# A change to a kernel

A Trainium2 kernel in Tile for eight cores. Each change is traced through the code before it is run; then its result is given, and at the end why.

## The inputs

From the reference program:

~~~python
kernel_name = 'mk_conv_seq_d1_conv_nchw128_aab832'
_drawn_inputs = setup_float32
def setup_float32(seed: int = 0):
    np.random.seed(seed)
    _w = jnp.asarray
    def _rec_inputs():
        import jax
        import jax.numpy as jnp
        _gk = jax.random.key(0)
        x = -0.0002928 + 1 * jax.random.normal(jax.random.fold_in(_gk, 1), (8, 128, 64, 64), jnp.float32)
        return x
    x = _rec_inputs()
    def _L0_conv_setup():
        import math
        import jax, jax.numpy as jnp
        import numpy as np
        def _unfold(x, kh, kw, dh, dw, ph, pw):
            n, c, h, w = x.shape
            xp = jnp.pad(x, ((0, 0), (0, 0), (ph, ph), (pw, pw)))
            patches = jnp.stack([xp[:, :, i * dh:i * dh + h, j * dw:j * dw + w] for i in range(kh) for j in range(kw)], axis=2)
            return patches
        key = jax.random.key(0)
        k1, k2, k3, k4 = jax.random.split(key, 4)
        n, c, h, w = (8, 128, 64, 64)
        x = jax.random.normal(k1, (n, c, h, w), dtype=jnp.float32)
        p1_w = 0.1 * jax.random.normal(k2, (1, c, h, 1), dtype=jnp.float32)
        p7_w = jax.random.normal(k3, (c, c), dtype=jnp.float32) / np.sqrt(c)
        p10_w = jax.random.normal(k4, (c * 21, c // 4), dtype=jnp.float32) / np.sqrt(c // 4)
        return {'x': x, 'p1_w': p1_w, 'p7_w': p7_w, 'p10_w': p10_w}
    _L0_conv_all = _L0_conv_setup()
    _L0_conv_in = {k: v for k, v in _L0_conv_all.items() if k in ('p1_w', 'p7_w', 'p10_w', )}
    del _L0_conv_all
    return {
        "x": x,
        "L0_conv_p1_w": _L0_conv_in["p1_w"],
        "L0_conv_p7_w": _L0_conv_in["p7_w"],
        "L0_conv_p10_w": _L0_conv_in["p10_w"],
    }
def setup_float32(seed=0):
    import zlib
    import numpy as np
    out = dict(_drawn_inputs(seed))
    spreads = {}
    factors = {}
    for name, (base, spread) in spreads.items():
        noise = np.random.default_rng([zlib.crc32(name.encode()), seed]).standard_normal(out[name].shape)
        drawn = base * np.exp(spread * noise) if base else spread * noise
        out[name] = jnp.asarray(drawn.astype(out[name].dtype))
    for name, factor in factors.items():
        out[name] = (out[name] * factor).astype(out[name].dtype)
    return out
def setup_inputs():
    return {k: jnp.asarray(v).astype(jnp.bfloat16) for k, v in setup_float32(0).items()}
~~~

## The kernel

This version passes the check below.

~~~python
import contextlib
import math
import numpy as np
import concourse.bass as bass
from concourse import mybir
from concourse.libnrt import (
    PhysicalAddress,
    get_dma_mask_from_physical,
    logical_to_physical_core_id,
)
G = 4
S = G
R = 64 // G
NEL = R * 64
H = NEL // 2
WINDOW = 5
SAMPLE = (1, 2, 3, 0)
BF = mybir.dt.bfloat16
F32 = mybir.dt.float32
ALU = mybir.AluOpType
ACTF = mybir.ActivationFunctionType
ENG = mybir.EngineType
def input_shard_spec():
    return {
        "x": ("core_b", None, None, None),
        "L0_conv_p1_w": (None, None, ("core_a", "hbm"), None),
    }
def _team(r):
    return (r >> 1) & 1
def _q(r):
    return ((r >> 2) << 1) | (r & 1)
def _peer(arm, rank):
    lg = arm.logical - arm.logical % 8 + rank
    ph = logical_to_physical_core_id(lg, arm.node_id_4 & 1, trn_type="TRN2")
    return PhysicalAddress.from_phys(ph), get_dma_mask_from_physical(arm.pa.phys, ph)
def _pick(mask, n):
    out, k = 0, 0
    for e in range(16):
        if mask >> e & 1 and k < n:
            out |= 1 << e
            k += 1
    assert k == n
    return out
def kernel(tc, ins, outs):
    nc = tc.nc
    x = ins["x"]
    p1 = ins["L0_conv_p1_w"]
    p7 = ins["L0_conv_p7_w"]
    p10 = ins["L0_conv_p10_w"]
    of = outs[0].rearrange("n c h w -> n c (h w)")
    xf = x.rearrange("n c h w -> n c (h w)")
    xfl = x.rearrange("n c h w -> (n c h w)")
    scale = 1.0 / 64.0 / math.sqrt(128 * 21)
    CHW = 4096
    IMG = 128 * CHW
    with contextlib.ExitStack() as st:
        pool = st.enter_context(tc.sbuf_pool(name="const", bufs=1))
        work = st.enter_context(tc.sbuf_pool(name="work", bufs=2))
        psU = st.enter_context(tc.psum_pool(name="psU", bufs=2))
        psT = st.enter_context(tc.psum_pool(name="psT", bufs=2))
        psA = st.enter_context(tc.psum_pool(name="psA", bufs=1))
        psO = st.enter_context(tc.psum_pool(name="psO", bufs=3))
        def tiles(nm, shape, n=S):
            return [pool.tile(shape, BF, name=f"{nm}{i}") for i in range(n)]
        evn = tiles("evn", [128, 2, H])
        ev0 = [tiles(f"ev0_{s}_", [128, 2, H], 2) for s in range(S)]
        ev1 = [tiles(f"ev1_{s}_", [128, 3, H], 2) for s in range(S)]
        eve = tiles("eve", [128, 2, H])
        mine = tiles("mine", [128, 2, H])
        exch = tiles("exch", [128, 4, 128])
        rel = tiles("rel", [128, 2, H])
        X = tiles("X", [128, 4, R, 64])
        Xf = [t.rearrange("p g r w -> p g (r w)") for t in X]
        xn = tiles("xn", [128, R, 64])
        xnf = [t.rearrange("p r w -> p (r w)") for t in xn]
        rp = tiles("rp", [128, R, 76])
        t1 = tiles("t1_", [128, R, 64])
        t2 = tiles("t2_", [128, R, 64])
        t12 = tiles("t12_", [128, R, 64])
        Wsb = pool.tile([128, 4, 7, 32], BF, name="Wsb")
        zz = pool.tile([128, 512], BF, name="zz")
        dm = pool.tile([1, 2], BF, name="dm")
        msk = pool.tile([96, 2], F32, name="msk")
        ident = pool.tile([128, 128], BF, name="ident")
        p1s = pool.tile([128, R], BF, name="p1s")
        p7s = pool.tile([128, 128], BF, name="p7s")
        p7T = pool.tile([128, 128], BF, name="p7T")
        p1b = pool.tile([128, R, 64], BF, name="p1b")
        tab = np.ones((8, 96, 2), np.float32)
        for r in range(8):
            if _q(r) == 0:
                tab[r, 0:96:3, 0] = 0
            if _q(r) == G - 1:
                tab[r, 2:96:3, 1] = 0
        tabt = nc.inline_tensor(tab)
        idt = nc.inline_tensor(np.eye(128, dtype=np.float32))
        st.enter_context(tc.manual_schedule())
        nc.scalar.dma_start(
            out=Wsb[0:96].rearrange("p g j o -> p g (j o)"),
            in_=p10.rearrange("(g p j) o -> p g (j o)", g=4, p=96),
        )
        pid_s = nc.sync.partition_id()
        pid_a = nc.scalar.partition_id()
        pid_p = nc.gpsimd.partition_id()
        is0 = pid_s == 0
        not0 = pid_s != 0
        off_s = ((pid_s // 4) * 2 + pid_s % 2) * NEL
        off_a = ((pid_a // 4) * 2 + pid_a % 2) * NEL
        off_p = ((pid_p // 4) * 2 + pid_p % 2) * NEL
        def dyn(off, n, ap):
            v = xfl[bass.ds(off, n)]
            return bass.AP(tensor=v.tensor, offset=v.offset, ap=ap)
        def ldx(eng, off, s, t, lo, n, **kw):
            return eng.dma_start(
                **kw,
                out=Xf[s][t:96:3, :, lo : lo + n],
                in_=dyn(off + (SAMPLE[s] * IMG + lo + 64 * (t - 1)), n, [[CHW, 32], [32 * CHW, 4], [1, n]]),
            )
        def ldrow(s, t, lo, off, **kw):
            return nc.sync.dma_start(
                **kw,
                out=Xf[s][t:96:3, :, lo : lo + 64],
                in_=dyn(off + SAMPLE[s] * IMG, 64, [[CHW, 32], [32 * CHW, 4], [1, 64]]),
            )
        def ldn(eng, off, s):
            return eng.dma_start(
                out=xnf[s][:], in_=dyn(off + SAMPLE[s] * IMG, NEL, [[CHW, 128], [1, NEL]])
            )
        def ldx_stage(s, lo=0, hi=9, **kw):
            l = [lambda: ldx(nc.sync, off_s, s, 1, 0, NEL), lambda: ldn(nc.sync, off_s, s)]
            if SAMPLE[s] == 0:
                l.append(lambda: ldx(nc.sync, off_s, s, 0, 64, NEL - 64, **kw))
            else:
                l.append(lambda: ldx(nc.sync, off_s, s, 0, 0, NEL, **kw))
            if SAMPLE[s] == S - 1:
                l.append(lambda: ldx(nc.sync, off_s, s, 2, 0, NEL - 64, **kw))
                l.append(lambda: ldrow(s, 2, NEL - 64, (off_s + NEL) % CHW, **kw))
            else:
                l.append(lambda: ldx(nc.sync, off_s, s, 2, 0, NEL, **kw))
            if s == 1:
                l.append(l.pop(1))
            if SAMPLE[s] == 0:
                l.append(lambda: ldrow(s, 0, 0, (off_s + (CHW - 64)) % CHW, **kw))
            return [f() for f in l[lo:hi]]
        nc.vector.memset(zz[:], 0.0)
        nc.vector.memset(dm[:], 0.0)
        nc.vector.memset(Wsb[96:128].bitcast(F32), 0.0)
        nc.vector.memset(X[0][96:128].bitcast(F32), 0.0)
        ldx(nc.gpsimd, off_p, 0, 2, 0, H)
        nc.gpsimd.dma_start(out=msk[:], in_=tabt[bass.ds(pid_p, 1)].rearrange("a p b -> (a p) b"))
        ldx(nc.sync, off_s, 0, 0, 0, H)
        ldx(nc.scalar, off_a, 0, 1, 0, H)
        ldx(nc.sync, off_s, 0, 0, H, H)
        nc.scalar.activation(out=dm[:], in_=dm[:], func=ACTF.Relu)
        ldx(nc.sync, off_s, 0, 2, H, H)
        ldx(nc.sync, off_s, 0, 1, H, H)
        ldn(nc.sync, off_s, 0)
        ldx_stage(1)
        ldx_stage(2, 0, 3)
        nc.gpsimd.dma_start(out=p1s[:], in_=p1.rearrange("a c h b -> (a c) (h b)"))
        nc.gpsimd.dma_start(out=ident[:], in_=idt[:])
        nc.gpsimd.dma_start(out=p7s[:], in_=p7[:])
        for n in range(9):
            pw = psO.tile([128, 512], F32, name="po", tag="po")
            nc.tensor.matmul(pw[:], zz[:, 0:128], zz[:], start=True, stop=True)
        flat = [t[:] for l in ev0 + ev1 + [evn, eve] for t in l] + [t[:, 0:3] for t in exch] + [t[:] for t in rel[1:]]
        cc = st.enter_context(
            tc.collective(replica_groups=[list(range(8))], shared_outs=flat, sems=6 * S + 5)
        )
        semA = cc.sems[0:S]
        semK = [[cc.sems[S + 2 * s + k] for k in range(2)] for s in range(S)]
        sx = list(cc.sems[3 * S :])
        semN = [[sx.pop()] * 2 for s in range(S - 1)] + [[sx.pop(), sx.pop()]]
        semR = [None] + [sx.pop() for s in range(1, S)]
        semP = [[semK[0][0], sx.pop()]] + [[sx.pop(), semK[1][1]]] + [[sx.pop(), sx.pop()] for s in range(2, S)]
        semE = [semK[0][1]] + [sx.pop() for s in range(1, S - 1)] + [semK[S - 1][1]]
        loc = sx.pop()
        assert not sx
        for s in range(S):
            nc.gpsimd.memset(rp[s][:, :, 0:6], 0.0)
            nc.gpsimd.memset(rp[s][:, :, 70:76], 0.0)
        nc.gpsimd.memset(X[1][96:128].bitcast(F32), 0.0)
        nc.gpsimd.memset(X[2][96:128].bitcast(F32), 0.0)
        def mask(s, e):
            r = 0 if e == 0 else R - 1
            v = X[s][0:96, :, r, :]
            nc.vector.tensor_scalar(v, v, msk[:, e : e + 1], None, ALU.mult)
        def mk_t1(s):
            (nc.gpsimd if s > 1 else nc.vector).tensor_tensor(t1[s][:], xn[s][:], p1b[:], ALU.mult)
        def mk_t2(s):
            nc.gpsimd.tensor_tensor(t2[s][:], xn[s][:], t1[s][:], ALU.add)
        def relu(s):
            nc.scalar.activation(out=rp[s][:, :, 6:70], in_=xn[s][:], func=ACTF.Relu)
        ORD = [3, 0, 1, 2, 4, 5, 6]
        def conv(s, k, pU, n0, n1, r0=0, r1=8):
            for n in range(n0, n1):
                j = ORD[n]
                dx = j - 3
                lo, hi = max(0, -dx), min(64, 64 - dx)
                for g in range(4):
                    nc.tensor.matmul(
                        pU[32 * g : 32 * g + 32, r0:r1, lo:hi],
                        Wsb[:, g, j, :],
                        X[s][:, g, 8 * k + r0 : 8 * k + r1, lo + dx : hi + dx],
                        start=(n == 0),
                        stop=(n == 6),
                        tile_position=(0, 32 * g),
                    )
        def convh(s, k, h, dve=False):
            return convr(s, k, 4 * h, 4 * h + 4, dve)
        def convr(s, k, r0, r1, dve=False):
            pU = psU.tile([128, 8, 64], F32, name="pU", tag="pU")
            conv(s, k, pU, 0, 7, r0, r1)
            U = work.tile([128, 384], BF, name="U", tag="U", bufs=4)
            n = 64 * (r1 - r0)
            (nc.vector.tensor_copy if dve else nc.scalar.copy)(
                U[:, 0:n], pU[:, r0:r1].rearrange("p r w -> p (r w)")
            )
            return U[:, 0:n]
        def t1trans(s, b0=0, b1=8, ps=psT):
            tag = "tp" if ps is psT else "po"
            tT = ps.tile([128, 8, 128], BF, name=tag, tag=tag)
            f = t1[s].rearrange("p r w -> p (r w)")
            for b in range(b0, b1):
                nc.tensor.transpose(tT[:, b - b0, :], f[:, 128 * b : 128 * b + 128], ident[:])
            return tT
        def t1evac(tT, n=8):
            t1T = work.tile([128, 8, 128], BF, name="t1T", tag="t1T")
            nc.scalar.copy(t1T[:, 0:n], tT[:, 0:n])
            return t1T
        def utrans(Us, dve=False):
            uT = psT.tile([128, 8, 128], BF, name="tp", tag="tp")
            blocks = [U[:, c : c + 128] for U in Us for c in range(0, U.shape[-1], 128)]
            n = len(blocks)
            for b in range(n):
                nc.tensor.transpose(uT[:, b, :], blocks[b], ident[:])
            UT = work.tile([128, 4, 128], BF, name="UT", tag="UT", bufs=3)
            (nc.vector.tensor_copy if dve else nc.scalar.copy)(UT[:, 0:n], uT[:, 0:n, :])
            return UT
        def amm(k, pA, UT, t1T, first, last, b0=0, b1=4):
            for b in range(b0, b1):
                i = nc.tensor.matmul(
                    pA[:], UT[:, b - b0, :], t1T[:, 4 * k + b, :],
                    start=(first and b == 0), stop=(last and b == 3),
                )
            return i
        def taps_a(s):
            rs = rp[s]
            a = work.tile([128, R, 68], BF, name="a", tag="a")
            nc.vector.tensor_tensor(a[:], rs[:, :, 0:68], rs[:, :, 6:74], ALU.add)
            return a
        def taps_m(s, a):
            b = work.tile([128, R, 64], BF, name="b", tag="b")
            nc.vector.tensor_tensor(b[:], a[:, :, 0:64], rp[s][:, :, 12:76], ALU.add)
            return b
        def taps_c(a, b):
            c = work.tile([128, R, 64], BF, name="c", tag="c")
            nc.vector.tensor_tensor(c[:], b[:], a[:, :, 3:67], ALU.add)
            return c
        def taps_b(s, a):
            return taps_c(a, taps_m(s, a))
        def qmm(s, k, c):
            r = slice(8 * k, 8 * k + 8)
            pQ = psO.tile([128, 8, 64], F32, name="po", tag="po")
            nc.tensor.matmul(pQ[:], p7T[:], c[:, r], start=True, stop=True)
            return pQ
        def qt12(s, k, pQ):
            r = slice(8 * k, 8 * k + 8)
            nc.vector.scalar_tensor_tensor(t12[s][:, r], pQ[:], -0.2, xn[s][:, r], ALU.mult, ALU.add)
        def parts(s, k):
            return 2 if s == S - 1 and k == 0 else 1
        def slot(s, k, r):
            if r == 1:
                return evn[s][:, k], semN[s][k]
            if r == 7:
                return eve[s][:, k], semE[s]
            if _team(r):
                return ev1[s][k][:, _q(r)], semK[s][k]
            return ev0[s][k][:, _q(r) - 2], semP[s][k]
        def arrivals(arm, s):
            need = {}
            for k in range(2):
                for r in range(1, 8):
                    sem = slot(s, k, r)[1]
                    t = evn[s] if r == 1 else eve[s] if r == 7 else (ev1 if _team(r) else ev0)[s][k]
                    via, n = (5, 1) if r == 7 and s else (r, parts(s, k))
                    e = need.setdefault(sem, [0, []])
                    e[0] += n * _peer(arm, via)[1].bit_count()
                    ap = t[:, k] if r == 1 else t[:]
                    if r == 1 or t not in e[2:]:
                        e[1].append(ap)
                        e.append(t)
            for sem, e in need.items():
                cc.wait_inc(sem, e[0], acquire=e[1])
        def relay(arm, s):
            if arm.logical % 8 != 5:
                return
            pa, mask_ = _peer(arm, 0)
            cc.wait_inc(semR[s], 16 * (parts(s, 0) + parts(s, 1)), acquire=[rel[s][:]])
            for k in range(2):
                cc.remote_dma(
                    eve[s][:, k], rel[s][:, k], remote_sem=semE[s], pid=pa.pnc, routing_id=pa.rid,
                    dma_engine_mask=mask_, local_sem=loc,
                )
        def send_a(s, pA):
            nc.scalar.mul(exch[s][:, 3], pA[:], scale)
            for arm in tc.SwitchCoreId([ENG.Pool], n=256):
                r = arm.logical % 8
                transfers = []
                used = 0
                for d, flip in ((1, 4), (2, 5), (3, 1)):
                    pa, mask_ = _peer(arm, r ^ flip)
                    m = _pick(mask_ & ~used, 4)
                    used |= m
                    transfers.append(
                        bass.RemoteDMATransfer(
                            dma_engine_mask=m,
                            srcs=[exch[s][:, 3]],
                            dsts=[bass.Dst(exch[s][:, d - 1, :], rid=pa.rid, pnc=pa.pnc, write_sem=semA[s].sem)],
                        )
                    )
                cc.remote_dma_fused(transfers, local_sem=loc)
                if s > 1:
                    relay(arm, s - 1)
            cc.wait_inc(semA[s], 12, acquire=[exch[s][:, 0:3]])
        def suma(s):
            V = work.tile([128, 2, 128], BF, name="V", tag="V")
            AT = work.tile([128, 128], BF, name="AT", tag="AT")
            nc.vector.tensor_tensor(V[:], exch[s][:, 0:2], exch[s][:, 2:4], ALU.add)
            nc.vector.tensor_tensor(AT[:], V[:, 0], V[:, 1], ALU.add)
            return AT
        stores = []
        def after(d, on):
            tc.add_manual_dep(
                d.ins, on.ins.name,
                mybir.DependencyInfo(mybir.DependencyClass.Sync, mybir.DependencyReason.DATA),
                reason="exchange first",
            )
        def store(out_ap, in_ap):
            d = nc.sync.dma_start(out=out_ap, in_=in_ap, cond=is0)
            if WINDOW <= len(stores) < 8 * S - 6:
                tc.add_manual_dep(
                    d.ins, stores[-WINDOW].ins.name,
                    mybir.DependencyInfo(mybir.DependencyClass.Sync, mybir.DependencyReason.DATA),
                    reason="store window",
                )
            stores.append(d)
            return d
        def orows(n, q0, nq, k):
            return of[n].rearrange("c (q k f) -> c q k f", q=4, k=2)[:, q0 : q0 + nq, k, :]
        def quarter(i):
            if i < 2:
                return psO.tile([128, 8, 64], F32, name="po", tag="po")
            return psU.tile([128, 8, 64], F32, name="pU", tag="pU")
        def summed(s, i, pO, slots):
            for j in slots:
                nc.tensor.matmul(
                    pO[:, 0:4], exch[s][:, j], t2[s][:, 4 * i : 4 * i + 4], start=(j == 3), stop=(j == 2)
                )
        def top(s, r0, r1, pO):
            nc.vector.tensor_tensor(
                mine[s].rearrange("p k (r w) -> p (k r) w", w=64)[:, r0:r1], pO, t12[s][:, r0:r1], ALU.max
            )
        def fin_last(s):
            pOs = [quarter(i) for i in range(4)]
            for i in range(4):
                summed(s, i, pOs[i], [3])
            for i in range(4):
                summed(s, i, pOs[i], [0, 1, 2])
            top(s, 0, 4, pOs[0][:, 0:4])
            ship(s, 0, 0)
            top(s, 4, 8, pOs[1][:, 0:4])
            ship(s, 0, 1)
            top(s, 8, 12, pOs[2][:, 0:4])
            top(s, 12, 16, pOs[3][:, 0:4])
            ship(s, 1, 0)
        def fin(s, k, AT):
            pO = psO.tile([128, 8, 64], F32, name="po", tag="po")
            nc.tensor.matmul(pO[:], AT[:], t2[s][:, 8 * k : 8 * k + 8], start=True, stop=True)
            top(s, 8 * k, 8 * k + 8, pO[:])
            ship(s, k, 0)
        def ship(s, k, p):
            f = H // parts(s, k)
            cut = slice(f * p, f * p + f)
            for arm in tc.SwitchCoreId([ENG.Pool], n=256):
                r_ = arm.logical % 8
                if r_ == 0:
                    if k == 0 and p == 0:
                        arrivals(arm, s)
                    continue
                if r_ == 7 and s:
                    to, dst, sem = 5, rel[s][:, k], semR[s]
                else:
                    to = 0
                    dst, sem = slot(s, k, r_)
                pa, mask_ = _peer(arm, to)
                cc.remote_dma(
                    dst[:, cut], mine[s][:, k, cut], remote_sem=sem, pid=pa.pnc, routing_id=pa.rid,
                    dma_engine_mask=mask_, local_sem=loc,
                )
        def relay_and_drain():
            for arm in tc.SwitchCoreId([ENG.Pool], n=256):
                r_ = arm.logical % 8
                pa, mask_ = _peer(arm, 0)
                b0, b5 = mask_.bit_count(), _peer(arm, 5)[1].bit_count() if r_ == 7 else 0
                msgs = [parts(s, 0) + parts(s, 1) for s in range(S)]
                nl = msgs[0] * b0 + sum(msgs[1:]) * (b5 if r_ == 7 else b0)
                if r_ == 5:
                    nl += 2 * (S - 1) * b0
                relay(arm, S - 1)
                cc.wait_inc(
                    loc, 12 * S + (nl if r_ else 0), block_collective=True,
                    acquire_for_writing=[t[:, 3] for t in exch]
                    + ([t[:] for t in mine] if r_ else [])
                    + ([t[:] for t in rel[1:]] if r_ == 5 else []),
                )
        def late(s):
            return s < S - 2
        def put_a(s):
            n0 = SAMPLE[s]
            store(of[n0][:, 0:H], mine[s][:, 0])
            if s == S - 1:
                store(of[n0][:, NEL : NEL + H], evn[s][:, 0])
                store(of[n0][:, H:NEL], mine[s][:, 1])
                store(of[n0][:, NEL + H : 2 * NEL], evn[s][:, 1])
            else:
                store(of[n0][:, H:NEL], mine[s][:, 1])
                store(of[n0][:, NEL : 2 * NEL], evn[s].rearrange("c k f -> c (k f)"))
            if s == 1:
                store(orows(n0, 2, 1, 0), ev0[s][0][:, 0:1])
            if not late(s):
                store(orows(n0, 2, 2, 0), ev0[s][0][:])
        def put_b(s, ex=None):
            n0, n1 = SAMPLE[s], S + SAMPLE[s]
            if late(s):
                d = store(orows(n0, 2 + s, 2 - s, 0), ev0[s][0][:, s:2])
                store(orows(n1, 0, 3, 0), ev1[s][0][:])
            else:
                d = store(orows(n1, 0, 3, 0), ev1[s][0][:])
            if ex is not None:
                after(d, ex)
            if s == 0:
                ldx_stage(3, 2, 9, cond=not0)
            store(orows(n0, 2, 2, 1), ev0[s][1][:])
            store(orows(n1, 0, 3, 1), ev1[s][1][:])
            store(of[n1][:, 3 * NEL :], eve[s].rearrange("c k f -> c (k f)"))
        mask(0, 0)
        nc.vector.tensor_copy(p1b[:], p1s[:].unsqueeze(2).to_broadcast([128, R, 64]))
        mask(0, 1)
        mk_t1(0)
        nc.vector.tensor_scalar(rp[0][:, :, 6:70], xn[0][:], 0.0, None, ALU.max)
        def psa():
            return psA.tile([128, 128], F32, name="pA", tag="pA")
        mk_t2(0)
        pA = psa()
        U0 = [convh(0, 0, 1), convh(0, 0, 0)][::-1]
        Ua = convh(0, 1, 0)
        UT0 = utrans(U0)
        Ub = convh(0, 1, 1, dve=True)
        t1Ta = t1evac(t1trans(0, 0, 4, psO), 4)
        UTa = utrans([Ua], dve=True)
        t1Tb = t1evac(t1trans(0, 4, 8, psO), 4)
        UTb = utrans([Ub], dve=True)
        mask(1, 0)
        mask(1, 1)
        amm(0, pA, UT0, t1Ta, True, False)
        amm(0, pA, UTa, t1Tb, False, False, 0, 2)
        pi = amm(0, pA, UTb, t1Tb, False, True, 2, 4)
        send_a(0, pA)
        for d in ldx_stage(2, 3, 4) + ldx_stage(3, 0, 2) + ldx_stage(2, 4, 9) + ldx_stage(3, 2, 9, cond=is0):
            tc.add_manual_dep(
                d.ins, pi.ins.name,
                mybir.DependencyInfo(mybir.DependencyClass.Sync, mybir.DependencyReason.DATA),
                reason="pace loads",
            )
        c = taps_b(0, taps_a(0))
        mk_t1(1)
        pt = psT.tile([128, 8, 128], BF, name="tp", tag="tp")
        nc.tensor.transpose(pt[:, 0, :], p7s[:], ident[:])
        nc.scalar.copy(p7T[:], pt[:, 0, :])
        relu(1)
        nc.gpsimd.memset(X[3][96:128].bitcast(F32), 0.0)
        mk_t1(2)
        mk_t2(1)
        for s in range(1, S):
            last = s == S - 1
            pA = psa()
            U0 = [convh(s, 0, 0), convh(s, 0, 1)]
            if s == 1:
                pQ = [qmm(0, k, c) for k in range(2)]
                t1T = t1evac(t1trans(1))
            if not last:
                relu(s + 1)
            if s == 1:
                AT = suma(0)
                qt12(0, 0, pQ[0])
                qt12(0, 1, pQ[1])
                UT0 = utrans(U0)
                fin(0, 0, AT)
                fin(0, 1, AT)
            else:
                AT = suma(s - 1)
                fin(s - 1, 0, AT)
                fin(s - 1, 1, AT)
                UT0 = utrans(U0)
            put_a(s - 1)
            if last:
                a = taps_a(s)
                b = taps_m(s, a)
            else:
                c = taps_b(s, taps_a(s))
                mask(s + 1, 0)
                mask(s + 1, 1)
            e = 6 if last else 4
            Ua = convr(s, 1, 0, e)
            Ub = convr(s, 1, e, 8)
            if last:
                amm(0, pA, UT0, t1T, True, False, 0, 2)
            UTa = utrans([Ua], dve=last)
            if last:
                c = taps_c(a, b)
            else:
                amm(0, pA, UT0, t1T, True, False)
            UTb = utrans([Ub])
            if last:
                amm(0, pA, UT0[:, 2:4], t1T, False, False, 2, 4)
            if not last:
                tTn = t1trans(s + 1, 0, 8, psO)
            amm(1, pA, UTa, t1T, False, False, 0, e // 2)
            pi = amm(1, pA, UTb, t1T, False, True, e // 2, 4)
            send_a(s, pA)
            put_b(s - 1, pi)
            qt12(s, 0, qmm(s, 0, c))
            qt12(s, 1, qmm(s, 1, c))
            if not last:
                t1T = t1evac(tTn)
                if s == 1:
                    mk_t1(3)
                mk_t2(s + 1)
        fin_last(S - 1)
        put_a(S - 1)
        put_b(S - 1)
        relay_and_drain()
~~~

## The check

Each version is built for the chip and then run in the instruction-level simulator with its race detector on. The run must end, and the outputs must be finite and agree with the reference within bounds. A version can fail by a data race, a semaphore race, a deadlock, NaN or inf, wrong values, a read of memory that it has not written, or a refusal by the build. The simulator fills memory that was never written with NaN and refuses most reads of bytes that still belong to an earlier tile. Tile gives a tile its slot at its first write; tiles of one tag take their slots in the order in which the code first writes them, while other ready work may be reordered; a deadlock over slots is found when the kernel is built. The race detector takes semaphore waits and drains, with what follows from them, as order. Queue order serves between TensorE's matmuls and transposes, except in the row-tile case below; on another engine it does not order a compute instruction's write after an earlier compute instruction's read, whatever the distance. It also counts as data races, when nothing orders them, two engines on one PSUM bank and 32-partition quadrant, reads included; two matmuls from different row tiles of one tiling mode into one bank and quadrant; and two Pool instructions in which different Q7 cores both read or both write the same 16 partitions, the cores being counted from each operand's start partition. A wait on an engine's compute instruction covers its earlier compute instructions. Most reads of SBUF or PSUM bytes last written under another tensor's name are refused, padding included.

## Change 1, to the kernel above

~~~diff
--- before.py
+++ after.py
@@ -165,13 +165,13 @@
             nc.tensor.matmul(pw[:], zz[:, 0:128], zz[:], start=True, stop=True)
         flat = [t[:] for l in ev0 + ev1 + [evn, eve] for t in l] + [t[:, 0:3] for t in exch] + [t[:] for t in rel[1:]]
         cc = st.enter_context(
-            tc.collective(replica_groups=[list(range(8))], shared_outs=flat, sems=6 * S + 5)
+            tc.collective(replica_groups=[list(range(8))], shared_outs=flat, sems=5 * S + 6)
         )
         semA = cc.sems[0:S]
         semK = [[cc.sems[S + 2 * s + k] for k in range(2)] for s in range(S)]
         sx = list(cc.sems[3 * S :])
         semN = [[sx.pop()] * 2 for s in range(S - 1)] + [[sx.pop(), sx.pop()]]
-        semR = [None] + [sx.pop() for s in range(1, S)]
+        semR = [None] + [semN[s][0] for s in range(1, S)]
         semP = [[semK[0][0], sx.pop()]] + [[sx.pop(), semK[1][1]]] + [[sx.pop(), sx.pop()] for s in range(2, S)]
         semE = [semK[0][1]] + [sx.pop() for s in range(1, S - 1)] + [semK[S - 1][1]]
         loc = sx.pop()
~~~

### Trace

1. The diff, hunk by hunk. The collective's count changes from `sems=6 * S + 5` to `sems=5 * S + 6`. The `semR` entries for s = 1..3 stop popping from `sx` and become `semN[s][0]`. No buffer, PSUM bank, pool tag, shape or data index is altered. Because three pops vanish, `semP`, `semE[1..2]` and `loc` get other indices in `cc.sems`.

2. Is the count right? S = 4, so the old count is 29 and the new one 26. `semA` takes cc.sems[0:4] and `semK` takes 4..11 (S + 2s + k runs from 4 to 11). `sx` is cc.sems[12:], 14 entries. The pops are: `semN` three singles plus two for the last s = 5; `semR` 0; `semP` 1 + 1 + 2 + 2 = 6; `semE` `range(1, S - 1)` = 2; `loc` 1. The total is 14, so `assert not sx` holds and no pop meets an empty list. `semN` is built on the line before `semR`, so the name exists.

3. Which semaphores are distinct after the shift? Each pop yields a new entry, and `sx` starts at index 12, beyond `semA` and `semK`. `loc` is the last pop and shares with nothing. The only new alias is `semR[s]` with `semN[s][0]`.

4. Who increments `semN[s]`, and where? `slot` returns it only for `r == 1`. In `ship`, rank 1 takes the else branch, `to = 0`, so the increments land on core 0. For s = 1, 2 both k use one semaphore; for s = 3, k = 0 and k = 1 have separate ones.

5. Who increments `semR[s]`? `if r_ == 7 and s: to, dst, sem = 5, rel[s][:, k], semR[s]` sends from rank 7 to rank 5. The increments land on core 5. The Trainium skill states 256 hardware semaphores per NeuronCore, so one index on core 0 and the same index on core 5 are two counters.

6. Can any increment reach the wrong copy? On core 0, rank 7's own sends go to core 5 when s > 0; its data reaches core 0 through `relay` with `remote_sem=semE[s]`, not `semR`. For s = 0, rank 7 uses `slot(0, k, 7)`, which gives `semE[0]`; `semR[0]` is None and `relay` is never called with 0, since `if s > 1: relay(arm, s - 1)` starts at 1. On core 5, rank 1 never sends to 5 in `ship`. Core 5's copy therefore receives rank 7's messages only, and core 0's copy rank 1's only.

7. Are the wait values still met? Core 5: s = 1, `16 * (1 + 1)` = 32 against two messages; s = 2 the same; s = 3, `parts(3, 0)` = 2 and `parts(3, 1)` = 1, so 48 against three sends, all on `semN[3][0]`. Core 0 in `arrivals`: for s = 1 the key `semN[1][0]` collects k = 0 and k = 1 from r = 1, two messages; for s = 3 `semN[3][0]` collects two parts and `semN[3][1]` one. These sums are unchanged.

8. Does one core wait on the shared index twice? Rank 0 waits in `arrivals`, and `relay` returns at once unless `arm.logical % 8` is 5. Rank 5 never enters `arrivals`, which stands under `if r_ == 0`. Each core thus makes one wait on the index.

9. Could `wait_inc` add amounts over arms of a switch, making core 5 expect core 0's count too? The inside of `cc.wait_inc` is not printed. `relay_and_drain` waits on `loc` with different `nl` in different arms, and the arms are separate per-core programs; the printed lines give no cross-arm sum.

10. Does acquisition still name the right bytes? Rank 5 acquires `rel[s][:]`; rank 0 acquires `evn[s]` and the rest. Key identity in `need` is by semaphore, and `semR` is never a key there, so no `ap` list mixes. `rel[1:]` stays in `flat`.

11. Does earlier s overlap a later one? Index s differs for each sample, so a sample-2 message from rank 7 cannot meet the sample-1 wait.

12. Weighing: the riskiest new access is the counter shared between rank 1's arrivals and rank 7's relay input. The differing destinations, `to = 0` against `to, dst, sem = 5`, close it, with one waiter per core. The residual doubt is the unseen bookkeeping of `wait_inc` across arms. The forecast is a pass.

Verdict before the run: it passes the check (chance of passing: 86 in 100).

### Result

The version failed with a semaphore race.

~~~text
concourse.bass_interp.WorkerRaceCondition: Worker process crashed during simulation: 6 (exit code 1)
Worker 6 raised bass_rust.SemaphoreRace: core 7 (I-1824) increments semaphore 125:collective_24_88 from 32 to 48 and is ordered neither after SP (I-17623)'s wait for it >= 32 nor after Pool (I-7032) (incremented it to 32), which that wait counted: on hardware it may land first and be what that wait saw instead.
~~~

## Trying a fix

Core 7 adds 16 to a semaphore standing at 32, unordered with SP's wait for 32 and the Pool increment that reached 32. With `s` nonzero core 7 ships only to core 5, on `semR[s]`, now `semN[s][0]`. In `ship`, arm 0 announces 32 there for `evn[s]`; core 5's arm announces nothing, so the join pads core 5 by 32. `put_a` reads `evn[s]` and waits for 32 on every core. Rank 7's messages come on top, declared only later in `relay`. The `semR` line set this off, for s = 1, 2 and 3. Core 5 can announce rank 7's count in the same switch, equal to core 0's. For s = 3, 48 against 32 would differ, so each half uses `semN[3][k]`. That keeps 26 semaphores.

~~~diff
--- before.py
+++ after.py
@@ -172,5 +172,5 @@
         sx = list(cc.sems[3 * S :])
         semN = [[sx.pop()] * 2 for s in range(S - 1)] + [[sx.pop(), sx.pop()]]
-        semR = [None] + [semN[s][0] for s in range(1, S)]
+        semR = [None] + [semN[s] for s in range(1, S)]
         semP = [[semK[0][0], sx.pop()]] + [[sx.pop(), semK[1][1]]] + [[sx.pop(), sx.pop()] for s in range(2, S)]
         semE = [semK[0][1]] + [sx.pop() for s in range(1, S - 1)] + [semK[S - 1][1]]
@@ -293,9 +293,14 @@
             for sem, e in need.items():
                 cc.wait_inc(sem, e[0], acquire=e[1])
+        def inbound(s):
+            if s < S - 1:
+                cc.wait_inc(semR[s][0], 16 * (parts(s, 0) + parts(s, 1)), acquire=[rel[s][:]])
+            else:
+                for k in range(2):
+                    cc.wait_inc(semR[s][k], 16 * parts(s, k), acquire=[rel[s][:, k]])
         def relay(arm, s):
             if arm.logical % 8 != 5:
                 return
             pa, mask_ = _peer(arm, 0)
-            cc.wait_inc(semR[s], 16 * (parts(s, 0) + parts(s, 1)), acquire=[rel[s][:]])
             for k in range(2):
                 cc.remote_dma(
@@ -389,6 +394,8 @@
                         arrivals(arm, s)
                     continue
+                if r_ == 5 and s and k == 0 and p == 0:
+                    inbound(s)
                 if r_ == 7 and s:
-                    to, dst, sem = 5, rel[s][:, k], semR[s]
+                    to, dst, sem = 5, rel[s][:, k], semR[s][k]
                 else:
                     to = 0
~~~

Arms 0 and 5 now announce the same totals on each shared index: 32 for s = 1 and 2, then 32 and 16 for s = 3. Core 5 needs no padding, and SP's wait counts all of rank 7's increments. SP on core 5 now really waits for rank 7, but rank 7's exchange involves only ranks 2, 3 and 6, so no cycle appears. The remaining risk is how an acquisition made in one switch arm carries into the later relay arm. Chance of passing: 83 in 100.

The patched version passed the check.

The patched version passes, so announcing core 5's count beside core 0's satisfies the check; it was not run on a chip. The patch removes the reported race and keeps 26 semaphores. It gives up the early wait on core 5: SP there now waits for rank 7's messages, though its stores are skipped. Equal totals of 32 and 16 rest on `bit_count()` being 16 in `arrivals`, which is not printed. No other printed place needs mending.

## Why change 1 failed

The deciding rule is the settled one for eight cores: arms may announce different totals on one slot, and the join pads the others up to the largest. A wait after the join therefore runs on every core, and `cond=is0` makes only the copy conditional.

Before the change, `semR[s]` had an entry of its own from `sx.pop()`. Core 5's copy of `semN[s]` then gained only its padding, and rank 7's messages went to another counter.

On a chip the reported pair would likely do no harm, since core 5's early SP wait guards stores that `cond=is0` skips while the relay waits for its own full count: only the checker objects.

The trace in hindsight. Step 9 asked the deciding question, whether counts in different arms interact, and closed it with "the printed lines give no cross-arm sum". The join's padding supplies the interaction.

Step 8's "Each core thus makes one wait on the index" was also false. It counted only the announcements in `arrivals` and `relay`, and left out `put_a`, which is called outside any switch. Step 12's "one waiter per core" repeats the error. Step 6's claim that core 5's copy receives rank 7's messages only omitted the local Pool increment. Step 4 is right that rank 1's increments land on core 0, but its list of who increments `semN[s]` left out the padding too. Core 0's copy does not get rank 1's messages only either: it is padded in turn for the count that `relay` announces in core 5's arm.

Step 7's message sums per sender hold, but left out padding. The patched version makes these same sums meet in one switch, half by half for s = 3. The count of 26 and the 14 pops in step 2 are right.

Step 1 named the wrong indices: the pops come from the end of `sx`, so `semN` moves (from 28..24 to 25..21) while `semP`, `semE` and `loc` keep theirs. Step 10's "`semR` is never a key there" is false too, since `semN[s][0]` is now the same semaphore, although the lists in `need` still do not mix. Step 5 is right that cores hold separate counters; that did not help, because both uses meet on core 5's own copy.

To carry over. When one collective semaphore is given to two roles announced in different core arms, list for each core the join's padding and the waits after the join as well as the remote senders.
